# A change to a kernel

A Trainium2 kernel in raw Bass. Each change is traced through the code before it is run; then its result is given, and at the end why.

## The inputs

From the reference program:

~~~python
kernel_name = 'mk_conv_attn_hybrid_d2_conv_nhwc256_f9d7fa'
~~~

The reference program's inputs, by name, type and shape:

~~~text
x: float32 [4, 56, 56, 256]
L0_conv_Wq: float32 [256, 32]
L0_conv_bq: float32 [32]
L0_conv_Wk: float32 [256, 32]
L0_conv_bk: float32 [32]
L0_conv_Wv: float32 [256, 256]
L0_conv_bv: float32 [256]
L0_conv_rpb: float32 [8, 13, 13]
L0_conv_Wp: float32 [256, 256]
L0_conv_bp: float32 [256]
L1_attn_w_qkv: float32 [256, 768]
L1_attn_b_qkv: float32 [768]
L1_attn_w_out: float32 [256, 256]
L1_attn_b_out: float32 [256]
L1_ffn_gate_w: float32 [256, 8]
L1_ffn_gate_b: float32 [8]
L1_ffn_w1: float32 [8, 256, 1024]
L1_ffn_b1: float32 [8, 1024]
L1_ffn_w2: float32 [8, 1024, 256]
L1_ffn_b2: float32 [8, 256]
~~~

## The kernel

This version passes the check below. Parts that the changes do not touch are left out, as marked.

~~~python
from contextlib import ExitStack
import numpy as np
import concourse.bass as bass
from concourse import mybir
F32 = mybir.dt.float32
F32R = mybir.dt.float32r
U32 = mybir.dt.uint32
U8 = mybir.dt.uint8
ALU = mybir.AluOpType
ACT = mybir.ActivationFunctionType
AX_X = mybir.AxisListType.X
B, H, W, C = 4, 56, 56, 256
N = H * W
T = B * N
TT = 112
NT = N // TT
GW = 4 * TT
NG = N // GW
CC = C // 128
# ... lines 20 to 23 left out
HT = N // NH
TR = HT // H
QT = 29
CASES = (1, -1, -3, -5, -7)
EXP, FF = 8, 1024
CAP = -(-5 * T // (4 * EXP))
# ... lines 30 to 41 left out
        self.eng, self.sem, self.base, self.n = eng, sem, base, 0
    def after(self, instruction):
        self.n += 1
        instruction.then_inc(self.sem, 1)
        self.eng.wait_ge(self.sem, self.base + self.n)
def inverse_root(dve, ch, out, variance, eps, spread, rooted, n):
    dve.tensor_scalar(out, variance, eps, None, ALU.add).then_inc(spread, 1)
# ... lines 49 to 53 left out
def layer0_bias_tables(nc, A, S):
    with ExitStack() as ctx:
# ... lines 56 to 58 left out
        loaded = ctx.enter_context(nc.semaphore("rpb_loaded"))
        filled = ctx.enter_context(nc.semaphore("far_filled"))
        negated = ctx.enter_context(nc.semaphore("rpb_negated"))
        stored = ctx.enter_context(nc.semaphore("tables_filled"))
        placed = ctx.enter_context(nc.semaphore("rows_placed"))
# ... lines 64 to 66 left out
        def _(dve):
            dve.memset(far[:, :], FAR).then_inc(filled, 1)
            dve.wait_ge(loaded, 16)
            dve.tensor_scalar(rn[:, :], rp[:, :], -1.0, None, ALU.mult).then_inc(negated, 1)
# ... lines 71 to 103 left out
def layer0_project(nc, A, S):
    with ExitStack() as ctx:
        def sb(name, shape, dt=F32):
            return ctx.enter_context(nc.sbuf_tensor("p0_" + name, shape, dt))
        def sem(name):
            return ctx.enter_context(nc.semaphore("p0_" + name))
        idn = sb("idn", [TT, TT])
# ... lines 111 to 118 left out
        stats = sb("stats", [128, CC, NG, 6])
        mv = sb("mv", [128, CC, 2])
# ... lines 121 to 123 left out
        rstd = sb("rstd", [128, CC])
# ... lines 125 to 129 left out
        PS = ctx.enter_context(nc.psum_tensor("p0_ps", [128, 8, 512], F32))
        consts, loaded, turned, copied = sem("consts"), sem("loaded"), sem("turned"), sem("copied")
        stat, grouped, normed, chain = sem("stat"), sem("grouped"), sem("normed"), sem("chain")
# ... lines 133 to 138 left out
        def _(sp):
            for dst, src in ((idn[:, :], A["eye"][0:TT, 0:TT]), (blk[:, :], A["group_mean"]),
# ... lines 141 to 147 left out
                sp.dma_start(dst, src).then_inc(consts, 16)
            with sp.Fori(0, B) as b:
# ... lines 150 to 156 left out
                sp.sem_inc(image_done, 1)
        @block.tensor
        def _(pe):
            pe.wait_ge(consts, 144)
            with pe.Fori(0, B) as b:
                pe.wait_ge(loaded, (b + 1) * 16)
                for k in range(CC * NG):
                    g, c = divmod(k, CC)
                    if k >= 4:
                        pe.wait_ge(copied, b * (CC * NG) + k - 3)
# ... lines 167 to 169 left out
                    last.then_inc(turned, 1)
# ... lines 171 to 173 left out
                pe.wait_ge(normed, (b + 1) * CC)
# ... lines 175 to 190 left out
        def _(act):
            with act.Fori(0, B) as b:
                for k in range(CC * NG):
                    g, c = divmod(k, CC)
                    act.wait_ge(turned, b * (CC * NG) + k + 1)
                    act.activation(xT[:, c, GW * g:GW * g + GW], PS[:, k % 4, 0:GW], ACT.Copy).then_inc(copied, 1)
# ... lines 197 to 199 left out
        def _(dve):
            dve.memset(idle[:, :], 0.0)
            dve.wait_ge(consts, 144)
            with dve.Fori(0, B) as b:
                ch = Count(dve, chain, b * CHAIN)
                for k in range(CC * NG):
                    g, c = divmod(k, CC)
                    dve.wait_ge(copied, b * (CC * NG) + k + 1)
# ... lines 208 to 217 left out
                dve.tensor_tensor(vv[:, :], dd[:, :], mv[:, :, 1], ALU.add).then_inc(stat, 1)
                dve.wait_ge(grouped, b * 2 + 2)
                inverse_root(dve, ch, rstd[:, :], PS[:, 5, 0:CC], 1e-5, spread, rooted, b + 1)
                for c in range(CC):
                    dve.tensor_scalar(xT[:, c, :], xT[:, c, :], gm[:, c:c + 1], rstd[:, c:c + 1],
                                      ALU.subtract, ALU.mult).then_inc(normed, 1)
# ... lines 224 to 232 left out
                for j in range(NT):
                    dve.wait_ge(v_made, b * NT + j + 1)
                    dve.tensor_tensor(vs[:, j, :], PS[0:TT, 4 + j % 4, 0:C], bvb[:, :], ALU.add).then_inc(v_read, 1)
                assert ch.n == CHAIN
                dve.wait_ge(image_done, b + 1)
def layer0_attend(nc, A, S):
    with ExitStack() as ctx:
        def sb(name, shape, dt=F32):
            return ctx.enter_context(nc.sbuf_tensor("n0_" + name, shape, dt))
        def sem(name):
            return ctx.enter_context(nc.semaphore("n0_" + name))
        PAD = TR
        KW = 8 * W
# ... lines 246 to 250 left out
        idn = sb("idn", [TT, TT])
        bias = sb("bias", [TT, 4, 5, KW])
# ... lines 253 to 266 left out
        PS = ctx.enter_context(nc.psum_tensor("n0_ps", [128, 8, 512], F32))
        consts, zeroed, bias_done = sem("consts"), sem("zeroed"), sem("bias_done")
        bias_loaded = [sem("bias_loaded0"), sem("bias_loaded1")]
        loaded, queries_placed, keys_placed = sem("loaded"), sem("queries_placed"), sem("keys_placed")
        values_placed, scored, maxed = sem("values_placed"), sem("scored"), sem("maxed")
        exped, inverted, normed, turned = sem("exped"), sem("inverted"), sem("normed"), sem("turned")
        copied, mixed, out_read, stored = sem("copied"), sem("mixed"), sem("out_read"), sem("stored")
        steps = sem("steps")
# ... lines 275 to 277 left out
        def _(sp):
            def load(g, b, it):
                if it is not None:
                    sp.wait_ge(queries_placed, it)
                    sp.wait_ge(keys_placed, it)
                    sp.wait_ge(values_placed, it)
                for hh in range(4):
                    tok = g * (4 * HT) + hh * HT
                    for term in range(4):
                        rows = slice(32 * hh + 4 * term, 32 * hh + 4 * term + 4)
                        sp.dma_start(qn[rows, :, PAD:PAD + HT],
                                     S["qk0"][b, term // 2, 0:32, tok:tok + HT].rearrange("(s c) t -> c s t", c=LR))\
                          .then_inc(loaded, 16)
                        sp.dma_start(kn[rows, :, :].bitcast(F32),
                                     S["qk0"][b, (0, 1, 1, 0)[term], 32:64, tok:tok + HT]
                                     .rearrange("(s c) t -> c s t", c=LR)).then_inc(loaded, 16)
                for s in range(SUB):
                    src = S["v0"][b, g * (4 * HT):(g + 1) * (4 * HT), HD * s:HD * s + HD]
                    sp.dma_start(vn[14 * s:14 * s + 14, :, :], src.rearrange("(m t) d -> t m d", t=14))\
                      .then_inc(loaded, 16)
# ... lines 298 to 306 left out
            sp.sem_inc(stored, 16)
            sp.wait_ge(zeroed, 2)
            load(0, 0, None)
            sp.dma_start(idn[:, :], A["eye"][0:TT, 0:TT]).then_inc(consts, 16)
# ... lines 311 to 322 left out
        def _(pe):
            pe.wait_ge(consts, 16)
            with pe.Fori(0, 2 * B) as it:
                pe.wait_ge(keys_placed, it + 1)
                pe.wait_ge(queries_placed, it + 1)
                for n in range(4 * QT + MIX):
# ... lines 329 to 337 left out
                    if TURN <= n < U + TURN:
                        m = n - TURN
                        pe.wait_ge(normed, it * U + m + 1)
                        if m >= 3:
                            pe.wait_ge(copied, it * U + m - 2)
# ... lines 343 to 345 left out
                        last.then_inc(turned, 1)
                    if n >= MIX:
                        r, c = divmod(n - MIX, 4)
                        if c == 0:
                            pe.wait_ge(copied, it * U + 4 * r + 4)
# ... lines 351 to 363 left out
        def _(dve):
            def read_out(it, r):
# ... lines 366 to 368 left out
                t0, t1 = (7, 14) if r == 0 else (0, 7) if r == QT - 1 else (0, 14)
# ... lines 370 to 375 left out
            with dve.Fori(0, 2) as g:
# ... lines 377 to 382 left out
                dve.sem_inc(steps, 1)
                with dve.Fori(0, B) as b:
# ... lines 385 to 388 left out
                    for n in range(4 * (QT - 1) + READ + 1):
                        if n < U:
# ... lines 391 to 394 left out
                            dve.sem_inc(steps, 1)
# ... lines 396 to 399 left out
                        if NORM <= n < U + NORM:
                            m = n - NORM
                            dve.wait_ge(inverted, it * U + m + 1)
                            dve.tensor_scalar(P[:, m % NP, :], P[:, m % NP, :], rc[:, m % 8:m % 8 + 1], None,
                                              ALU.mult).then_inc(normed, 1)
# ... lines 405 to 411 left out
        def _(act):
            with act.Fori(0, 2 * B) as it:
                act.wait_ge(loaded, (it + 1) * NLOAD)
                act.activation(vt[:, :, :], vn[:, :, :], ACT.Copy).then_inc(values_placed, 1)
                for n in range(U + COPY):
                    if n < U:
                        act.wait_ge(maxed, it * U + n + 1)
                        if n >= NP:
                            act.wait_ge(turned, it * U + n - NP + 1)
                        act.activation(P[:, n % NP, :], sm[:, n % NSM, :], ACT.Exp, bias=mx[:, n % 8:n % 8 + 1],
                                       scale=-1.0, accum_out=rs[:, n % 8:n % 8 + 1]).then_inc(exped, 1)
                    if n >= COPY:
                        m = n - COPY
                        act.wait_ge(turned, it * U + m + 1)
                        if m >= NPT and m % 4 == 0:
                            act.wait_ge(mixed, it * QT + (m - NPT) // 4 + 1)
                        act.activation(PTs[:, m % NPT, :], PS[0:TT, BT + m % 3, 0:KW], ACT.Copy).then_inc(copied, 1)
                act.wait_ge(mixed, (it + 1) * QT)
        @block.gpsimd
        def _(pool):
            with pool.Fori(0, 2 * B) as it:
                pool.wait_ge(loaded, (it + 1) * NLOAD)
                pool.sem_inc(steps, 1)
                pool.tensor_copy(kp[:, :, :], kn[:, :, :]).then_inc(keys_placed, 1)
                pool.wait_ge(scored, (it + 1) * U)
def layer0_output(nc, A, S):
    with ExitStack() as ctx:
        def sb(name, shape, dt=F32):
            return ctx.enter_context(nc.sbuf_tensor("o0_" + name, shape, dt))
        def sem(name):
            return ctx.enter_context(nc.semaphore("o0_" + name))
        QB = 4
        idn = sb("idn", [TT, TT])
# ... lines 445 to 451 left out
        xn = sb("xn", [TT, 4, C])
        xT = sb("xT", [128, CC, N])
        stats = sb("stats", [TT, NT, 6])
        mv = sb("mv", [TT, NT, 2])
        rstd = sb("rstd", [TT, NT])
# ... lines 457 to 462 left out
        steps = sem("steps")
        PS = ctx.enter_context(nc.psum_tensor("o0_ps", [128, 8, 512], F32))
        consts, loaded, made, summed, normed = sem("consts"), sem("loaded"), sem("made"), sem("summed"), sem("normed")
        turned, copied, chain = sem("turned"), sem("copied"), sem("chain")
# ... lines 467 to 473 left out
        def _(sp):
            sp.dma_start(bqk[:, :], A["b_qkv"][0:2 * C].rearrange("(q p) -> p q", p=128),
                         allow_slow_non_contiguous=True).then_inc(consts, 16)
            for dst, src in ((idn[:, :], A["eye"][0:TT, 0:TT]),
# ... lines 478 to 481 left out
                sp.dma_start(dst, src).then_inc(consts, 16)
            with sp.Fori(0, B) as b:
                sp.dma_start(yT[:, :, :], S["y0T"][bass.ds(b * 2, 2)].rearrange("c p n -> p c n")).then_inc(loaded, 16)
# ... lines 485 to 487 left out
                for q in range(QB):
                    sp.wait_ge(qk_split, b * (QB * NG) + (q + 1) * NG)
                    sp.sem_inc(steps, 1)
# ... lines 491 to 494 left out
                sp.sem_inc(steps, 1)
# ... lines 496 to 500 left out
                for w in range(2):
                    sp.wait_ge(part_stored[w], (b + 1) * (QB * 16))
                    sp.sem_inc(steps, 1)
                sp.wait_ge(v_stored, (b + 1) * 64)
                sp.sem_inc(steps, 1)
                sp.wait_ge(t_stored, (b + 1) * 16)
                sp.sem_inc(image_done, 1)
        @block.tensor
        def _(pe):
            pe.wait_ge(consts, 96)
            with pe.Fori(0, B) as b:
                pe.wait_ge(loaded, (b + 1) * 32)
                for j in range(NT):
# ... lines 514 to 518 left out
                    last.then_inc(made, 1)
                for g in range(NG):
                    pe.wait_ge(normed, b * NT + 4 * g + 4)
                    if g >= 2:
                        pe.wait_ge(copied, b * (CC * NG) + 2 * g - 2)
                    for c in range(CC):
# ... lines 525 to 527 left out
                        last.then_inc(turned, 1)
                pe.wait_ge(copied, (b + 1) * (CC * NG))
# ... lines 530 to 547 left out
        def _(act):
            with act.Fori(0, B) as b:
                root(act, rstd[:, :], spread, rooted, b + 1)
                for k in range(CC * NG):
                    g, c = divmod(k, CC)
                    act.wait_ge(turned, b * (CC * NG) + k + 1)
                    act.activation(xT[:, c, GW * g:GW * g + GW], PS[:, 4 + k % 4, 0:GW], ACT.Copy).then_inc(copied, 1)
                act.wait_ge(image_done, b + 1)
        @block.vector
        def _(dve):
            dve.memset(idle[:, :], 0.0)
            dve.wait_ge(consts, 96)
            with dve.Fori(0, B) as b:
# ... lines 561 to 565 left out
                for j in range(NT):
                    dve.wait_ge(made, b * NT + j + 1)
                    dve.tensor_tensor(ts[:, j, :], PS[0:TT, j % 4, 0:C], ts[:, j, :], ALU.add).then_inc(summed, 1)
# ... lines 569 to 578 left out
                for j in range(NT):
                    if j >= 4:
                        dve.wait_ge(turned, b * (CC * NG) + 2 * (j // 4))
                    dve.tensor_scalar(xn[:, j % 4, :], ts[:, j, :], mv[:, j, 0:1], rstd[:, j:j + 1],
                                      ALU.subtract, ALU.mult).then_inc(normed, 1)
                for n in range(QB * NG):
# ... lines 585 to 587 left out
                    dve.tensor_scalar(t, PS[:, n % 4, 0:GW], bqk[:, q:q + 1], float(C) ** -0.5 if q < 2 else 1.0,
                                      ALU.add, ALU.mult).then_inc(qk_read, 1)
# ... lines 590 to 603 left out
def layer1_attend(nc, A, S):
    with ExitStack() as ctx:
        def sb(name, shape, dt=F32):
            return ctx.enter_context(nc.sbuf_tensor("a1_" + name, shape, dt))
        def sem(name):
            return ctx.enter_context(nc.semaphore("a1_" + name))
# ... lines 610 to 619 left out
        idn = sb("idn", [128, 128])
# ... lines 621 to 636 left out
        PS = ctx.enter_context(nc.psum_tensor("a1_ps", [128, 8, 512], F32))
        MAX, MIX, SUM = 3, 6, 7
        consts, cleared, loaded, head_loaded = sem("consts"), sem("cleared"), sem("loaded"), sem("head_loaded")
# ... lines 640 to 645 left out
        steps = sem("steps")
        CHAIN = 5
        KGROUPS = [(5 * u, min(5 * u + 5, KT)) for u in range(KT // 5)]
# ... lines 649 to 663 left out
        def _(sp):
# ... lines 665 to 669 left out
            def load_kv(m, u):
                t0, t1 = KGROUPS[u]
# ... lines 672 to 714 left out
            sp.dma_start(idn[:, :], A["eye"]).then_inc(consts, 16)
# ... lines 716 to 726 left out
        def _(pe):
# ... lines 728 to 735 left out
            def turn_maxima(m):
                pe.wait_ge(chain, m * CHAIN + 2)
                pe.transpose(PS[0:4 * KT, MAX + 1, 0:128], top[:, :], idn[:, :]).then_inc(top_turned, 1)
            def mix(q, n):
# ... lines 740 to 744 left out
                if rows < 128:
                    pe.sem_inc(steps, 1)
# ... lines 747 to 801 left out
            pe.wait_ge(consts, 16)
            pe.wait_ge(cleared, 3)
# ... lines 804 to 811 left out
        def _(dve):
# ... lines 813 to 833 left out
            def divide(q, j):
# ... lines 835 to 838 left out
                dve.tensor_tensor(yo[:, j % 2, :], y[:, j % 2, :], sums[:, :], ALU.mult).then_inc(divided, 1)
# ... lines 840 to 860 left out
            dve.memset(tops[:, :, :], 0.0).then_inc(cleared, 1)
            dve.memset(ones[:, :], 1.0).then_inc(cleared, 1)
            dve.memset(kp[96:98, :, :].bitcast(F32), 1.0).then_inc(cleared, 1)
# ... lines 864 to 910 left out
        def _(pool):
            with pool.Fori(0, QUADS) as q:
                for j in range(NG):
                    for u in range(PAIRS):
                        for pair in range(2):
# ... lines 916 to 921 left out
                            pool.tensor_tensor(added2[:, a % 6, :, :], P[:, (2 * n + pair) % (2 * RING), :, :],
                                               P[:, (2 * n + 2 + pair) % (2 * RING), :, :], ALU.add).then_inc(added, 1)
                pool.wait_ge(summed, (q + 1) * (SUMS * NG))
def layer1_output(nc, A, S):
    with ExitStack() as ctx:
        def sb(name, shape, dt=F32):
            return ctx.enter_context(nc.sbuf_tensor("o1_" + name, shape, dt))
        def sem(name):
            return ctx.enter_context(nc.semaphore("o1_" + name))
        idn = sb("idn", [TT, TT])
# ... lines 932 to 937 left out
        xn = sb("xn", [TT, 4, C])
        xT = sb("xT", [128, CC, N])
        stats = sb("stats", [TT, NT, 6])
        mv = sb("mv", [TT, NT, 2])
        rstd = sb("rstd", [TT, NT])
# ... lines 943 to 946 left out
        PS = ctx.enter_context(nc.psum_tensor("o1_ps", [128, 8, 512], F32))
        consts, loaded, made, summed, normed = sem("consts"), sem("loaded"), sem("made"), sem("summed"), sem("normed")
        turned, copied, chain, gated, gate_read = sem("turned"), sem("copied"), sem("chain"), sem("gated"), sem("gate_read")
# ... lines 950 to 953 left out
        def _(sp):
            for dst, src in ((idn[:, :], A["eye"][0:TT, 0:TT]),
# ... lines 956 to 958 left out
                             (gbb[:, :], A["gate_b"].rearrange("(a n) -> a n", a=1).to_broadcast([TT, EXP]))):
                sp.dma_start(dst, src).then_inc(consts, 16)
            sp.wait_ge(zeroed, 1)
            sp.dma_start(S["t1"][T:T + 1, :], zero[:, :]).then_inc(zero_stored, 16)
            sp.wait_ge(zero_stored, 16)
            with sp.Fori(0, B) as b:
                sp.dma_start(yT[:, :, :], S["y1T"][bass.ds(b * 2, 2)].rearrange("c p n -> p c n")).then_inc(loaded, 16)
                sp.dma_start(ts[:, :, :], S["t0"][b].rearrange("(j p) c -> p j c", p=TT)).then_inc(loaded, 16)
                sp.wait_ge(summed, (b + 1) * NT)
                sp.dma_start(S["t1"][bass.ds(b * N, N), :].rearrange("(j p) c -> p j c", p=TT), ts[:, :, :])\
# ... lines 969 to 971 left out
                sp.dma_start(S["logits"][:, bass.ds(b * NT, NT), :], lg[:, :, :]).then_inc(stored, 16)
                sp.wait_ge(stored, (b + 1) * 48)
                sp.sem_inc(image_done, 1)
        @block.tensor
        def _(pe):
            pe.wait_ge(consts, 80)
            with pe.Fori(0, B) as b:
                pe.wait_ge(loaded, (b + 1) * 32)
                for j in range(NT):
# ... lines 981 to 985 left out
                    last.then_inc(made, 1)
                for g in range(NG):
                    pe.wait_ge(normed, b * NT + 4 * g + 4)
                    if g >= 2:
                        pe.wait_ge(copied, b * (CC * NG) + 2 * g - 2)
                    for c in range(CC):
                        for u in range(4):
                            last = pe.transpose(PS[:, 4 + (2 * g + c) % 4, TT * u:TT * u + TT],
                                                xn[:, u, 128 * c:128 * c + 128], idn[:, :])
                        last.then_inc(turned, 1)
                pe.wait_ge(copied, (b + 1) * (CC * NG))
                for j in range(NT):
                    if j >= 4:
                        pe.wait_ge(gate_read, b * NT + j - 3)
                    for c in range(CC):
                        last = pe.matmul(PS[0:TT, j % 4, 0:EXP], xT[:, c, TT * j:TT * j + TT], gw[:, c, :],
# ... lines 1002 to 1005 left out
        def _(act):
            with act.Fori(0, B) as b:
                root(act, rstd[:, :], spread, rooted, b + 1)
                for k in range(CC * NG):
                    g, c = divmod(k, CC)
                    act.wait_ge(turned, b * (CC * NG) + k + 1)
                    act.activation(xT[:, c, GW * g:GW * g + GW], PS[:, 4 + k % 4, 0:GW], ACT.Copy).then_inc(copied, 1)
                act.wait_ge(image_done, b + 1)
        @block.vector
        def _(dve):
            dve.memset(zero[:, :], 0.0).then_inc(zeroed, 1)
            dve.memset(idle[:, :], 0.0)
            dve.wait_ge(consts, 80)
            with dve.Fori(0, B) as b:
                ch = Count(dve, chain, b * CHAIN)
                dve.wait_ge(loaded, (b + 1) * 32)
                for j in range(NT):
                    last = dve.tensor_tensor(ts[:, j, :], ts[:, j, :], bob[:, :], ALU.add)
                ch.after(last)
                for j in range(NT):
                    dve.wait_ge(made, b * NT + j + 1)
                    dve.tensor_tensor(ts[:, j, :], PS[0:TT, j % 4, 0:C], ts[:, j, :], ALU.add).then_inc(summed, 1)
                    if j >= 1:
                        dve.wait_ge(summed, b * NT + j)
                        dve.bn_stats(stats[:, j - 1, :], ts[:, j - 1, :])
                dve.wait_ge(summed, (b + 1) * NT)
                ch.after(dve.bn_stats(stats[:, NT - 1, :], ts[:, NT - 1, :]))
                dve.tensor_copy(idle[:, 1:2], idle[:, 0:1])
                for j in range(NT):
                    last = dve.bn_aggr(mv[:, j, :], stats[:, j, :])
                ch.after(last)
                inverse_root(dve, ch, rstd[:, :], mv[:, :, 1], 1e-5, spread, rooted, b + 1)
                for j in range(NT):
                    if j >= 4:
                        dve.wait_ge(turned, b * (CC * NG) + 2 * (j // 4))
                    dve.tensor_scalar(xn[:, j % 4, :], ts[:, j, :], mv[:, j, 0:1], rstd[:, j:j + 1],
                                      ALU.subtract, ALU.mult).then_inc(normed, 1)
                for j in range(NT):
                    dve.wait_ge(gated, b * NT + j + 1)
                    dve.tensor_tensor(lg[:, j, :], PS[0:TT, j % 4, 0:EXP], gbb[:, :], ALU.add).then_inc(gate_read, 1)
                assert ch.n == CHAIN
                dve.wait_ge(image_done, b + 1)
def route(nc, A, S):
    with ExitStack() as ctx:
        def sb(name, shape, dt=F32):
            return ctx.enter_context(nc.sbuf_tensor("r_" + name, shape, dt))
        def sem(name):
            return ctx.enter_context(nc.semaphore("r_" + name))
        J = B * NT
        HALF = J // 2 * EXP
        lg = sb("lg", [TT, J, EXP])
        e1 = sb("e1", [TT, J, EXP])
        e2 = sb("e2", [TT, J, EXP])
        hot = sb("hot", [TT, J, EXP])
        back = sb("back", [TT, EXP])
        first = sb("first", [TT, EXP])
# ... lines 1062 to 1069 left out
        slotu = sb("slotu", [TT, J], U32)
        before = sb("before", [TT, EXP, J])
# ... lines 1072 to 1075 left out
        PS = ctx.enter_context(nc.psum_tensor("r_ps", [128, 4, 512], F32))
        loaded, chain, told, counted, shifted = sem("loaded"), sem("chain"), sem("told"), sem("counted"), sem("shifted")
        exped, table_cleared, scattered = sem("exped"), sem("table_cleared"), sem("scattered")
        emptied, placed = sem("emptied"), sem("placed")
        block = ctx.enter_context(nc.Block())
        def over_experts(x):
            return x.unsqueeze(2).to_broadcast([TT, J, EXP])
        def over_tokens(x):
            return x.unsqueeze(1).to_broadcast([TT, J, EXP])
        @block.sync
        def _(sp):
# ... lines 1087 to 1089 left out
            sp.wait_ge(emptied, 2)
            sp.dma_start(S["table"].rearrange("(p a) b -> p a b", p=112), empty[:, :, :]).then_inc(table_cleared, 16)
            sp.wait_ge(table_cleared, 16)
        @block.gpsimd
        def _(pool):
            pool.memset(empty[:, :, 0], float(T)).then_inc(emptied, 1)
            pool.memset(empty[:, :, 1], 0.0).then_inc(emptied, 1)
            pool.wait_ge(table_cleared, 16)
            pool.wait_ge(placed, 1)
            for j in range(J):
                pool.indirect_dma_start(out=S["table"], out_offset=bass.IndirectOffsetOnAxis(ap=slotu[:, j:j + 1], axis=0),
                                        in_=rows[:, j, :], in_offset=None, bounds_check=SLOTS - 1,
                                        oob_is_err=False).then_inc(scattered, 16)
            pool.wait_ge(scattered, 16 * J)
# ... lines 1104 to 1108 left out
        def _(pe):
            pe.wait_ge(told, 1)
# ... lines 1111 to 1115 left out
        def _(dve):
# ... lines 1117 to 1122 left out
            ch.after(dve.tensor_scalar(e1[:, :, :], e2[:, :, :], 0.0, None, ALU.is_ge))
            dve.sem_inc(shifted, 1)
            ch.after(dve.tensor_tensor(e1[:, :, :], e1[:, :, :], over_tokens(back[:, :]), ALU.mult))
            ch.after(dve.tensor_reduce(place[:, :], e1[:, :, :], AX_X, ALU.max))
            dve.tensor_tensor(hot[:, :, :], over_tokens(back[:, :]), over_experts(place[:, :]), ALU.is_equal)\
               .then_inc(told, 1)
            dve.wait_ge(exped, 1)
            ch.after(dve.tensor_reduce(prob[:, :], e2[:, :, :], AX_X, ALU.add))
            dve.wait_ge(counted, 4)
            for half in range(2):
                last = dve.tensor_copy(e1[:, half * (J // 2):(half + 1) * (J // 2), :],
                                       PS[0:TT, 2 + half, 0:HALF].rearrange("p (j e) -> p j e", e=EXP))
            ch.after(last)
            for e in range(EXP):
                last = dve.tensor_tensor_scan(out=before[:, e, :], data0=e1[:, :, e], data1=zeros[:, :], initial=0.0,
                                              op0=ALU.add, op1=ALU.add)
            ch.after(last)
            ch.after(dve.tensor_tensor(e1[:, :, :], before[:, :, :].rearrange("p e j -> p j e"), e1[:, :, :],
                                       ALU.subtract))
            for half in range(2):
                part = e1[:, half * (J // 2):(half + 1) * (J // 2), :]
                last = dve.tensor_tensor(part, PS[0:TT, half, 0:HALF].rearrange("p (j e) -> p j e", e=EXP), part,
                                         ALU.add)
            ch.after(last)
            ch.after(dve.tensor_tensor(e2[:, :, :], e1[:, :, :], hot[:, :, :], ALU.mult))
            ch.after(dve.tensor_reduce(pos[:, :], e2[:, :, :], AX_X, ALU.add))
            ch.after(dve.tensor_tensor(e2[:, :, :], hot[:, :, :], over_tokens(first[:, :]), ALU.mult))
            ch.after(dve.tensor_reduce(slot[:, :], e2[:, :, :], AX_X, ALU.add))
            ch.after(dve.tensor_scalar(kept[:, :], pos[:, :], float(CAP), float(2 * SLOTS), ALU.is_gt, ALU.mult))
            ch.after(dve.tensor_tensor(slot[:, :], slot[:, :], pos[:, :], ALU.add))
            ch.after(dve.tensor_tensor(slot[:, :], slot[:, :], kept[:, :], ALU.add))
            ch.after(dve.tensor_scalar(slotu[:, :], slot[:, :], -1.0, None, ALU.add))
            ch.after(dve.reciprocal(rows[:, :, 1], prob[:, :]))
            dve.tensor_copy(rows[:, :, 0], token[:, :]).then_inc(placed, 1)
def experts(nc, A, S):
    with ExitStack() as ctx:
        def sb(name, shape, dt=F32):
            return ctx.enter_context(nc.sbuf_tensor("e_" + name, shape, dt))
        def sem(name):
            return ctx.enter_context(nc.semaphore("e_" + name))
        FB = FF // 128
        ST = (CAP + 127) // 128
# ... lines 1165 to 1177 stand in the diff
        rstd = sb("rstd", [128, ST])
        xT = sb("xT", [128, 2, CC, 512])
        hT = sb("hT", [128, FB, 512])
        y = sb("y", [128, 2, C])
        none = sb("none", [128, C])
        fin = sb("fin", [128, 2, C], U8)
        nan = sb("nan", [128, 2, C], U8)
        yf = sb("yf", [128, 2, C])
# ... lines 1186 to 1195 stand in the diff
        def size(t):
            return 128 if t < ST - 1 else STAIL
# ... lines 1198 to 1277 stand in the diff
                        act.wait_ge(turned, e * (CC * SG) + g * CC + c + 1)
                        act.activation(xT[:, g % 2, c, 0:width(g)], PS[:, c, 0:width(g)], ACT.Copy).then_inc(copied, 1)
                    if g >= 1:
                        act.wait_ge(made, e * ST + 4 * g)
                    for f in range(FB):
# ... lines 1283 to 1324 stand in the diff
                        last = dve.bn_aggr(mv[0:size(t), t, :], stats[0:size(t), t, :])
                    ch.after(last)
                    inverse_root(dve, ch, rstd[:, 4 * g:tiles[-1] + 1], mv[:, 4 * g:tiles[-1] + 1, 1], 1e-5,
                                 spread, rooted, e * SG + g + 1)
                    for t in tiles:
# ... lines 1330 to 1344 stand in the diff
    "bias": [NH, 5, TT, 8 * W],
    "qk0": [B, 2, 64, N],
    "v0": [B, N, C],
    "y0T": [2 * B, 128, N],
    "t0": [B, N, C],
    "q1": [2, 2 * B, 128, N],
    "k1": [2, 2 * B, 128, N],
    "v1": [2 * B, 128, KT, 128],
    "neg": [2, 4 * KT, 128],
    "y1T": [2 * B, 128, N],
    "t1": [T + 1, C],
    "logits": [TT, B * NT, EXP],
    "table": [SLOTS, 2],
}
INPUTS = {
    "x": "x", "L0_conv_Wq": "Wq0", "L0_conv_bq": "bq0", "L0_conv_Wk": "Wk0", "L0_conv_bk": "bk0",
    "L0_conv_Wv": "Wv0", "L0_conv_bv": "bv0", "L0_conv_rpb": "rpb", "L0_conv_Wp": "Wp0", "L0_conv_bp": "bp0",
    "L1_attn_w_qkv": "w_qkv", "L1_attn_b_qkv": "b_qkv", "L1_attn_w_out": "w_out", "L1_attn_b_out": "b_out",
    "L1_ffn_gate_w": "gate_w", "L1_ffn_gate_b": "gate_b", "L1_ffn_w1": "w1", "L1_ffn_b1": "b1",
    "L1_ffn_w2": "w2", "L1_ffn_b2": "b2",
}
def shape_constants():
    one = np.ones((128, 1), np.float32)
    group = C // 32
    return {
        "eye": np.eye(128, dtype=np.float32),
        "group_mean": np.kron(np.eye(128 // group, dtype=np.float32), np.full((group, group), 1.0 / group, np.float32)),
        "qk_scale": np.concatenate([one[:32] * np.float32(-HD ** -0.5), one[:32]]),
        "upper": np.triu(np.ones((TT, TT), np.float32)),
        "back": np.tile(np.arange(EXP, 0, -1, dtype=np.float32), (TT, 1)),
        "first": np.tile(np.arange(EXP, dtype=np.float32) * CAP, (TT, 1)),
        "token": np.arange(T, dtype=np.float32).reshape(B * NT, TT).T.copy(),
    }
def build(nc, A, S):
    A = dict(A)
    A["x"] = A["x"].rearrange("b h w c -> b (h w) c")
    A["out_rows"] = A["out"].rearrange("b h w c -> (b h w) c")
    A["out"] = A["out"].rearrange("b h w c -> b (h w) c")
    for stage in STAGES:
        stage(nc, A, S)
def kernel(**inputs):
# ... lines 1386 to 1388 left out
    arrays, A = {}, {}
# ... lines 1390 to 1392 left out
        A[short] = nc.dram_tensor("in_" + short, a.shape, mybir.dt.from_np(a.dtype), kind="ExternalInput").ap()
    A["out"] = nc.dram_tensor("result", (B, H, W, C), F32, kind="ExternalOutput").ap()
    S = {n: nc.dram_tensor("scratch_" + n, s, F32, kind="Internal").ap() for n, s in SCRATCH.items()}
# ... lines 1396 to 1398 left out
~~~

## The check

Each version is built for the chip and then run in the instruction-level simulator with its race detector on. The run must end, and the outputs must be finite and agree with the reference within bounds. A version can fail by a data race, a semaphore race, a deadlock, NaN or inf, wrong values, a read of memory that it has not written, or a refusal by the build. The simulator fills memory that was never written with NaN and refuses most reads of bytes that still belong to an earlier tile.

## Change 1, to the kernel above

~~~diff
--- before.py
+++ after.py
@@ -1165,13 +1165,13 @@
         STAIL = CAP - 128 * (ST - 1)
         SG = (ST + 3) // 4
         idn = sb("idn", [128, 128])
-        w1 = sb("w1", [128, CC, FF])
-        w2 = sb("w2", [128, FB, C])
-        b1 = sb("b1", [128, FB])
-        b2b = sb("b2b", [128, C])
-        tab = sb("tab", [128, ST, 2])
-        tok = sb("tok", [128, ST], U32)
-        xg = sb("xg", [128, ST, C])
+        w1 = sb("w1", [128, 2, CC, FF])
+        w2 = sb("w2", [128, 2, FB, C])
+        b1 = sb("b1", [128, 2, FB])
+        b2b = sb("b2b", [128, 2, C])
+        tab = sb("tab", [128, 2, ST, 2])
+        tok = sb("tok", [128, 2, ST], U32)
+        xg = sb("xg", [128, 2, ST, C])
         xn = sb("xn", [128, 4, C])
         stats = sb("stats", [128, ST, 6])
         mv = sb("mv", [128, ST, 2])
@@ -1186,10 +1186,11 @@
         idle = sb("idle", [128, 2])
         spread, rooted = sem("spread"), sem("rooted")
         PS = ctx.enter_context(nc.psum_tensor("e_ps", [128, 8, 512], F32))
-        consts, cleared, loaded, told, gathered = sem("consts"), sem("cleared"), sem("loaded"), sem("told"), sem("gathered")
+        consts, cleared, told, gathered = sem("consts"), sem("cleared"), sem("told"), sem("gathered")
+        loaded = [sem("loaded0"), sem("loaded1")]
         chain, normed, turned, copied = sem("chain"), sem("normed"), sem("turned"), sem("copied")
         hidden, relued, made, finished = sem("hidden"), sem("relued"), sem("made"), sem("finished")
-        read, expert_done = sem("read"), sem("expert_done")
+        read = sem("read")
         scattered = [sem("scattered0"), sem("scattered1")]
         steps = sem("steps")
         CHAIN = 3 * SG + 4 * ST
@@ -1198,80 +1199,106 @@
         def width(g):
             return min(512, CAP - 512 * g)
         block = ctx.enter_context(nc.Block())
+        def for_experts(engine, expert):
+            with engine.Fori(0, EXP // 2 - 1) as i:
+                expert(i, 0, True)
+                expert(i, 1, True)
+            expert(EXP // 2 - 1, 0, True)
+            expert(EXP // 2 - 1, 1, False)
         @block.sync
         def _(sp):
+            def load(e, p):
+                sp.dma_start(tab[:, p, 0:ST - 1, :],
+                             S["table"][bass.ds(e * CAP, 128 * (ST - 1)), :].rearrange("(t p) b -> p t b", p=128))\
+                  .then_inc(loaded[p], 16)
+                sp.dma_start(tab[0:STAIL, p, ST - 1, :], S["table"][bass.ds(e * CAP + 128 * (ST - 1), STAIL), :])\
+                  .then_inc(loaded[p], 16)
+                sp.dma_start(w1[:, p, :, :], A["w1"][e].rearrange("(c p) n -> p c n", p=128)).then_inc(loaded[p], 16)
+                sp.dma_start(w2[:, p, :, :], A["w2"][e].rearrange("(c p) n -> p c n", p=128)).then_inc(loaded[p], 16)
+                sp.dma_start(b1[:, p, :], A["b1"][e].rearrange("(c p) -> p c", p=128),
+                             allow_slow_non_contiguous=True).then_inc(loaded[p], 16)
+                sp.dma_start(b2b[:, p, :], A["b2"][bass.ds(e, 1), :].to_broadcast([128, C])).then_inc(loaded[p], 16)
             sp.dma_start(idn[:, :], A["eye"]).then_inc(consts, 16)
             sp.wait_ge(cleared, 1)
-            with sp.Fori(0, EXP) as e:
-                sp.dma_start(tab[:, 0:ST - 1, :],
-                             S["table"][bass.ds(e * CAP, 128 * (ST - 1)), :].rearrange("(t p) b -> p t b", p=128))\
-                  .then_inc(loaded, 16)
-                sp.dma_start(tab[0:STAIL, ST - 1, :], S["table"][bass.ds(e * CAP + 128 * (ST - 1), STAIL), :])\
-                  .then_inc(loaded, 16)
-                sp.dma_start(w1[:, :, :], A["w1"][e].rearrange("(c p) n -> p c n", p=128)).then_inc(loaded, 16)
-                sp.dma_start(w2[:, :, :], A["w2"][e].rearrange("(c p) n -> p c n", p=128)).then_inc(loaded, 16)
-                sp.dma_start(b1[:, :], A["b1"][e].rearrange("(c p) -> p c", p=128),
-                             allow_slow_non_contiguous=True).then_inc(loaded, 16)
-                sp.dma_start(b2b[:, :], A["b2"][bass.ds(e, 1), :].to_broadcast([128, C])).then_inc(loaded, 16)
-                for w in scattered:
-                    sp.wait_ge(w, (e + 1) * (8 * ST))
-                sp.sem_inc(expert_done, 1)
+            load(0, 0)
+            load(1, 1)
+            with sp.Fori(0, EXP // 2 - 1) as i:
+                for p in range(2):
+                    for w in scattered:
+                        sp.wait_ge(w, (2 * i + p + 1) * (8 * ST) + 16)
+                        sp.sem_inc(steps, 1)
+                    load(2 * i + p + 2, p)
+            for w in scattered:
+                sp.wait_ge(w, EXP * (8 * ST) + 16)
         @block.gpsimd
         def _(pool):
-            with pool.Fori(0, EXP) as e:
+            def gather(e, p):
                 pool.wait_ge(told, e + 1)
                 pool.sem_inc(steps, 1)
                 for t in range(ST):
-                    pool.indirect_dma_start(out=xg[0:size(t), t, :], out_offset=None, in_=S["t1"],
-                                            in_offset=bass.IndirectOffsetOnAxis(ap=tok[0:size(t), t:t + 1], axis=0))\
+                    pool.indirect_dma_start(out=xg[0:size(t), p, t, :], out_offset=None, in_=S["t1"],
+                                            in_offset=bass.IndirectOffsetOnAxis(ap=tok[0:size(t), p, t:t + 1], axis=0))\
                         .then_inc(gathered, 16)
+            def expert(i, p, more):
+                e = 2 * i + p
+                if more:
+                    gather(e + 1, 1 - p)
                 for t in range(ST):
                     pool.wait_ge(finished, e * ST + t + 1)
                     pool.sem_inc(steps, 1)
                     pool.indirect_dma_start(out=A["out_rows"],
-                                            out_offset=bass.IndirectOffsetOnAxis(ap=tok[0:size(t), t:t + 1], axis=0),
+                                            out_offset=bass.IndirectOffsetOnAxis(ap=tok[0:size(t), p, t:t + 1], axis=0),
                                             in_=yf[0:size(t), t % 2, :], in_offset=None, bounds_check=T - 1,
                                             oob_is_err=False).then_inc(scattered[t % 2], 16)
-                pool.wait_ge(expert_done, e + 1)
+            for w in scattered:
+                pool.sem_inc(w, 16)
+            gather(0, 0)
+            for_experts(pool, expert)
         @block.tensor
         def _(pe):
-            pe.wait_ge(consts, 16)
-            with pe.Fori(0, EXP) as e:
-                pe.wait_ge(loaded, (e + 1) * 96)
+            def turn(e, g):
+                tiles = range(4 * g, min(4 * g + 4, ST))
+                pe.wait_ge(normed, e * ST + tiles[-1] + 1)
+                for c in range(CC):
+                    if g >= 1:
+                        pe.wait_ge(copied, e * (CC * SG) + (g - 1) * CC + c + 1)
+                    for t in tiles:
+                        last = pe.transpose(PS[:, c, 128 * (t % 4):128 * (t % 4) + size(t)],
+                                            xn[0:size(t), t % 4, 128 * c:128 * c + 128],
+                                            idn[0:size(t), 0:size(t)])
+                    last.then_inc(turned, 1)
+            def expert(i, p, more):
+                e = 2 * i + p
+                pe.wait_ge(loaded[p], (i + 1) * 96)
+                turn(e, 0)
                 for g in range(SG):
                     tiles = range(4 * g, min(4 * g + 4, ST))
-                    pe.wait_ge(normed, e * ST + tiles[-1] + 1)
-                    for c in range(CC):
-                        if g >= 1:
-                            pe.wait_ge(copied, e * (CC * SG) + (g - 1) * CC + c + 1)
-                        for t in tiles:
-                            last = pe.transpose(PS[:, c, 128 * (t % 4):128 * (t % 4) + size(t)],
-                                                xn[0:size(t), t % 4, 128 * c:128 * c + 128],
-                                                idn[0:size(t), 0:size(t)])
-                        last.then_inc(turned, 1)
                     pe.wait_ge(copied, e * (CC * SG) + (g + 1) * CC)
                     for f in range(FB):
                         n = g * FB + f
                         if n >= 3:
                             pe.wait_ge(relued, e * (SG * FB) + n - 2)
                         for c in range(CC):
-                            last = pe.matmul(PS[:, 2 + n % 3, 0:width(g)], w1[:, c, 128 * f:128 * f + 128],
+                            last = pe.matmul(PS[:, 2 + n % 3, 0:width(g)], w1[:, p, c, 128 * f:128 * f + 128],
                                              xT[:, g % 2, c, 0:width(g)], start=(c == 0), stop=(c == CC - 1))
                         last.then_inc(hidden, 1)
+                    if g < SG - 1:
+                        turn(e, g + 1)
                     pe.wait_ge(relued, e * (SG * FB) + (g + 1) * FB)
                     for t in tiles:
-                        if t >= 2:
-                            pe.wait_ge(read, e * ST + t - 1)
+                        pe.wait_ge(read, e * ST + t + 1)
                         for f in range(FB):
                             last = pe.matmul(PS[0:size(t), 5 + t % 2, 0:C],
-                                             hT[:, f, 128 * (t % 4):128 * (t % 4) + size(t)], w2[:, f, :],
+                                             hT[:, f, 128 * (t % 4):128 * (t % 4) + size(t)], w2[:, p, f, :],
                                              start=(f == 0), stop=(f == FB - 1))
                         last.then_inc(made, 1)
-                pe.wait_ge(expert_done, e + 1)
+            pe.wait_ge(consts, 16)
+            for_experts(pe, expert)
         @block.scalar
         def _(act):
-            with act.Fori(0, EXP) as e:
-                act.wait_ge(loaded, (e + 1) * 96)
+            def expert(i, p, more):
+                e = 2 * i + p
+                act.wait_ge(loaded[p], (i + 1) * 96)
                 for g in range(SG):
                     root(act, rstd[:, 4 * g:min(4 * g + 4, ST)], spread, rooted, e * SG + g + 1)
                     for c in range(CC):
@@ -1283,42 +1310,45 @@
                         n = g * FB + f
                         act.wait_ge(hidden, e * (SG * FB) + n + 1)
                         act.activation(hT[:, f, 0:width(g)], PS[:, 2 + n % 3, 0:width(g)], ACT.Relu,
-                                       bias=b1[:, f:f + 1]).then_inc(relued, 1)
-                act.wait_ge(expert_done, e + 1)
+                                       bias=b1[:, p, f:f + 1]).then_inc(relued, 1)
+                act.wait_ge(made, (e + 1) * ST)
+            for_experts(act, expert)
         @block.vector
         def _(dve):
             dve.memset(idle[:, :], 0.0)
             dve.memset(mv[:, :, :], 0.0)
             dve.memset(none[:, :], 0.0)
-            dve.memset(tab[:, ST - 1, :], float(T)).then_inc(cleared, 1)
-            with dve.Fori(0, EXP) as e:
+            dve.memset(tab[:, :, ST - 1, :], float(T)).then_inc(cleared, 1)
+            dve.sem_inc(read, 2)
+            def tell(i, p):
+                dve.wait_ge(loaded[p], (i + 1) * 96)
+                dve.tensor_copy(tok[:, p, :], tab[:, p, :, 0]).then_inc(told, 1)
+            def expert(i, p, more):
+                e = 2 * i + p
                 ch = Count(dve, chain, e * CHAIN)
-                dve.wait_ge(loaded, (e + 1) * 96)
-                dve.tensor_copy(tok[:, :], tab[:, :, 0]).then_inc(told, 1)
                 def finish(t):
                     s = size(t)
                     y_, f_, n_, o_ = (v[0:s, t % 2, :] for v in (y, fin, nan, yf))
                     dve.wait_ge(made, e * ST + t + 1)
-                    dve.tensor_tensor(y_, PS[0:s, 5 + t % 2, 0:C], b2b[0:s, :], ALU.add).then_inc(read, 1)
-                    dve.wait_ge(read, e * ST + t + 1)
-                    ch.after(dve.tensor_scalar(y_, y_, tab[0:s, t, 1:2], None, ALU.mult))
+                    dve.tensor_tensor(y_, PS[0:s, 5 + t % 2, 0:C], b2b[0:s, p, :], ALU.add).then_inc(read, 1)
+                    dve.wait_ge(read, e * ST + t + 3)
+                    ch.after(dve.tensor_scalar(y_, y_, tab[0:s, p, t, 1:2], None, ALU.mult))
                     dve.tensor_scalar(f_, y_, 0.0, 0.0, ALU.mult, ALU.is_equal)
                     dve.tensor_tensor(n_, y_, y_, ALU.not_equal)
-                    if t >= 2:
-                        dve.wait_ge(scattered[t % 2], e * (8 * ST) + 16 * (t // 2))
+                    dve.wait_ge(scattered[t % 2], e * (8 * ST) + 16 * (t // 2) + 16)
                     ch.after(dve.tensor_scalar(o_, y_, -1.0e4, 1.0e4, ALU.max, ALU.min))
                     dve.tensor_copy(idle[:, 1:2], idle[:, 0:1])
                     ch.after(dve.copy_predicated(o_, n_, none[0:s, :]))
                     dve.tensor_copy(idle[:, 1:2], idle[:, 0:1])
                     ch.after(dve.copy_predicated(o_, f_, y_))
-                    dve.tensor_tensor(o_, o_, xg[0:s, t, :], ALU.add).then_inc(finished, 1)
+                    dve.tensor_tensor(o_, o_, xg[0:s, p, t, :], ALU.add).then_inc(finished, 1)
                 for g in range(SG):
                     tiles = range(4 * g, min(4 * g + 4, ST))
                     for t in tiles:
                         s = size(t)
                         if t == 0:
                             dve.wait_ge(gathered, (e + 1) * (16 * ST))
-                        last = dve.bn_stats(stats[0:s, t, :], xg[0:s, t, :])
+                        last = dve.bn_stats(stats[0:s, t, :], xg[0:s, p, t, :])
                     ch.after(last)
                     dve.tensor_copy(idle[:, 1:2], idle[:, 0:1])
                     for t in tiles:
@@ -1330,15 +1360,18 @@
                         s = size(t)
                         if g >= 1:
                             dve.wait_ge(turned, e * (CC * SG) + g * CC)
-                        dve.tensor_scalar(xn[0:s, t % 4, :], xg[0:s, t, :], mv[0:s, t, 0:1], rstd[0:s, t:t + 1],
+                        dve.tensor_scalar(xn[0:s, t % 4, :], xg[0:s, p, t, :], mv[0:s, t, 0:1], rstd[0:s, t:t + 1],
                                           ALU.subtract, ALU.mult).then_inc(normed, 1)
                     if g >= 1:
                         for t in range(4 * g - 4, 4 * g):
                             finish(t)
+                    if g == 1 and more:
+                        tell(i + p, 1 - p)
                 for t in range(4 * SG - 4, ST):
                     finish(t)
                 assert ch.n == CHAIN, ch.n
-                dve.wait_ge(expert_done, e + 1)
+            tell(0, 0)
+            for_experts(dve, expert)
 STAGES = (layer0_bias_tables, layer0_project, layer0_attend, layer0_output, layer1_attend, layer1_output, route, experts)
 SCRATCH = {
     "toeplitz": [W, NH * RPB, W],
~~~

### Trace

1. Hunks in order.
 - Hunk 1: `w1, w2, b1, b2b, tab, tok, xg` gain a second slot indexed by `p`.
 - Hunk 2: `loaded` becomes a pair, and `expert_done` goes.
 - Hunk 3: `for_experts` runs `Fori(0, 3)` with two experts per trip, plus two experts unrolled. SP prefetches with `load`. Pool gets `gather`, called one expert ahead, and presets both `scattered` by 16. PE gets `turn`, called one group early, and waits on `read` with a bias of 2. ACT takes `loaded[p]`.
 - Hunk 4: ACT's tail wait becomes `made`. DVE presets `read` by 2, gets `tell`, and the scattered wait in `finish` is biased by 16.
 - Hunk 5: DVE calls `tell` for the next expert at g == 1, and the `expert_done` wait goes.

2. Constants. T = 4·3136 = 12544, CAP = 62720/32 = 1960, ST = 16, STAIL = 40, SG = 4, FB = 8. So `8 * ST` is 128, which is eight scatters of 16 per parity and expert.

3. Space. The doubled buffers per partition are w1 16384, w2 16384, b1 64, b2b 2048, tab 256, tok 128 and xg 32768 bytes. With idn, xn, xT, hT, y, none, fin, nan, yf and the small tiles the sum is near 104 KB. The Trainium skill's SBUF page leaves about 208 KiB usable, so there is room.

4. Slot indices. Expert e = 2i+p. The next expert has slot 1-p, and its trip number is i for p = 0 and i+1 for p = 1, so `tell(i + p, 1 - p)` names it correctly. For e = 0 it waits for `loaded[1]` ≥ 96, met by `load(1, 1)`. For e = 1 it waits for `loaded[0]` ≥ 192, met by `load(2, 0)`. The last expert, 7, has `more` False. Six DMAs of 16 give 96 per load.

5. Can `load(2, 0)` overwrite slot 0 while expert 0 reads it? SP first waits for both `scattered` ≥ 128+16 = 144. That needs all sixteen scatters, each behind its `finished`, which is behind the PE, ACT and DVE work on that tile. The chain covers w1, w2, b1, b2b, tab and tok. The reload is ordered.

6. First reads. `dve.memset(tab[:, :, ST - 1, :], float(T))` fills both slots' tail columns before `cleared`, and SP waits for `cleared` before loading. Columns 0 to 14 come from the load, and `tell` waits for the load before copying to `tok`. Every byte of `tok[:, p, :]` is written before `gather`, because `gather` waits for `told`.

7. Does the shared `gathered` mix two experts? DVE's wait for expert e is `gathered` ≥ (e+1)·256. The gathers of e+1 need `told` ≥ e+2, which DVE increments only after passing that wait. No mixing is possible.

8. PE order in expert 0. `turn(0, 0)` needs normed ≥ 4. The g = 0 matmuls need copied ≥ 2. `turn(0, 1)` needs normed ≥ 8, which DVE gives in its g = 1 pass before any `finish`. It waits copied ≥ 1 and then ≥ 2 before reusing PSUM banks 0 and 1. The w2 matmuls then wait for `read` ≥ 1, 2, 3, 4 for t = 0..3. The preset 2 opens t = 0 and 1; t = 2 needs one real `finish`. Bank 5 + t % 2 is thus reused only after its reader.

9. ACT at g = 1 copies banks 0 and 1, then waits for made ≥ 4 before rewriting hT. `made` 3 and 4 need `finish(0)` and `finish(1)` to raise `read` to 3 and 4. Neither of those needs hT for g = 1, so this part has no cycle of its own.

10. The output ring. Pool's `pool.sem_inc(w, 16)` puts both `scattered` at 16. In `finish(t)` of expert 0, `dve.wait_ge(scattered[t % 2], e * (8 * ST) + 16 * (t // 2) + 16)` asks for 16 at t = 0 and 1, which the preset meets. At t = 2 it asks `scattered[0]` ≥ 32, and at t = 3 `scattered[1]` ≥ 32. The preset supplies 16 of each, so t = 2 needs the completed scatter of tile 0. The bias keeps the old meaning for t ≥ 2.

11. Can Pool issue that scatter by then? Pool's stream is: presets, `gather(0, 0)` (told ≥ 1, met by `tell(0, 0)`), then `expert(0, 0, True)`. Its first statement is `if more:` / `gather(e + 1, 1 - p)`, which starts with `pool.wait_ge(told, e + 1)` for the argument e+1 = 1, so told ≥ 2. The scatter loop comes after it in the same stream.

12. Who raises `told` to 2? Only `tell`, on DVE. The first call is before the loop and gives 1. The second stands in expert 0 at `if g == 1 and more:`, placed after `for t in range(4 * g - 4, 4 * g):` / `finish(t)`, that is after `finish(0)` to `finish(3)`. DVE therefore reaches it only past the waits of t = 2 and t = 3.

13. Closing the circle. DVE stands in `finish(2)` at `scattered[0]` ≥ 32 with the value 16. Pool stands in `gather(1, 1)` at `told` ≥ 2 with the value 1. Does anything else raise either semaphore? `scattered` is incremented only by the preset and by Pool's scatters; `told` only by `tell`. Both streams run their waits in program order, and the diff prints every line between. No third party can free either one.

14. Does another fault come earlier? Up to `finish(2)` of expert 0 the accesses are ordered by `gathered`, `normed`, `turned`, `copied`, `hidden`, `relued`, `made` and `read`, among others. The presets cannot be mistaken: `scattered` ≥ 16 can be met before any scatter only by the preset. The indirect DMAs and operands keep their form, with one more fixed index.

15. Ranking. The cycle between Pool's early gather and DVE's late `tell` is certain on every schedule, in the first expert, with slots of only two `yf` tiles against four calls of `finish`. No ordering or space fault was found before it. The forecast is a run that stops with DVE at `scattered[0]` and Pool at `told`, with PE, ACT and SP then waiting behind them.

Verdict before the run: it deadlocks (chance of passing: 3 in 100).

### Result

The version deadlocked.

~~~text
DeadlockException: Deadlock detected!
simulate(): machine quiescent with 7 timeline(s) still parked — deadlock:
  Core 0: PL waits for DVE, DVE waits for PL.
  The program has branches, so an instruction said to be still to come may never run.
  Core 0: PL is stuck at I-29257 (EventSemaphore, just before kernel.py:1239): e_told (Sem216) is 1 and must be >= 2. DVE I-32003 (TensorCopy, kernel.py:1325) would add 1, but comes 25 instructions after I-31956, where DVE is stuck; 2 more instructions would add to it.
  Core 0: DVE is stuck at I-31956 (TensorScalarPtr, kernel.py:1339): e_scattered0 (Sem229) is 16 and must be >= 32. PL I-29314 (DMACopy, kernel.py:1249) would add 16, but comes 36 instructions after I-29257, where PL is stuck; 31 more instructions would add to it.
  Core 0: SP is stuck at I-29114 (EventSemaphore, just before kernel.py:1211): e_scattered0 (Sem229) is 16 and must be >= 144. PL I-29314 (DMACopy, kernel.py:1249) would add 16, but comes 36 instructions after I-29257, where PL is stuck; 31 more instructions would add to it.
  Core 0: PE is stuck at I-29971 (RegisterAlu, just before kernel.py:1266): e_normed (Sem221) is 8 and must be >= 12. DVE I-31839 (TensorScalarPtr, kernel.py:1363) adds 1 on each pass of its loop, and DVE is stuck in that loop at I-31956; 63 more instructions would add to it.
  Core 0: ACT is stuck at I-31310 (Activation, kernel.py:53): e_spread (Sem212) is 2 and must be >= 3. DVE I-31829 (TensorScalarPtr, kernel.py:48) adds 1 on each pass of its loop, and DVE is stuck in that loop at I-31956; 15 more instructions would add to i
~~~

## Trying a fix

Steps 10 to 13 found this fault. PL at kernel.py:1239 is `gather(1, 1)` with e_told at 1 of 2; DVE at kernel.py:1339 is `finish(2)` with e_scattered0 at 16 of 32. The repair must place `tell` ahead of the finishes, which keeps Pool's early gather.

~~~diff
--- before.py
+++ after.py
@@ -1363,9 +1363,9 @@
                         dve.tensor_scalar(xn[0:s, t % 4, :], xg[0:s, p, t, :], mv[0:s, t, 0:1], rstd[0:s, t:t + 1],
                                           ALU.subtract, ALU.mult).then_inc(normed, 1)
+                    if g == 1 and more:
+                        tell(i + p, 1 - p)
                     if g >= 1:
                         for t in range(4 * g - 4, 4 * g):
                             finish(t)
-                    if g == 1 and more:
-                        tell(i + p, 1 - p)
                 for t in range(4 * SG - 4, ST):
                     finish(t)
~~~

`told` reaches e+2 before any `finish` of expert e, so Pool can pass its gather and issue the scatters. The moved wait needs the load of e+1, which rests on the scatters of e-1 only; all of those stand earlier in Pool's stream, so no new cycle appears. Slot 1-p is free by then, and counts and space stay the same. The remaining risk is an ordering fault across experts that the early stop hid, now that `expert_done` is gone. Chance of passing: 87 in 100.

The patched version stopped with an error in the simulator.

~~~text
RuntimeError: Attempt to update semaphore #229 e_scattered0 in software dma but it must start at 0 and instead its value is 16
~~~

### A second try, on top of the first

The run stopped with another error and reports no deadlock; the first fault appears gone, and one that it hid now shows. The message says `e_scattered0` must start at 0 for a software DMA, yet holds 16. Pool's `pool.sem_inc(w, 16)`, added by change 1, gives both `scattered` that 16 before the first scatter. That scatter is issued by Pool, so it is a software DMA. The Trainium skill's page "DMA: Bandwidth & Descriptors" also asks for 0 at first DMA use. A repair must drop the preset and the matching 16 in all three waits, two on SP and one in `finish`. Each then counts the same scatters; for expert 0, t = 0 and 1 the threshold is 0, met at once. `read` is raised by compute only and keeps its preset.

~~~diff
--- before.py
+++ after.py
@@ -1226,9 +1226,9 @@
                 for p in range(2):
                     for w in scattered:
-                        sp.wait_ge(w, (2 * i + p + 1) * (8 * ST) + 16)
+                        sp.wait_ge(w, (2 * i + p + 1) * (8 * ST))
                         sp.sem_inc(steps, 1)
                     load(2 * i + p + 2, p)
             for w in scattered:
-                sp.wait_ge(w, EXP * (8 * ST) + 16)
+                sp.wait_ge(w, EXP * (8 * ST))
         @block.gpsimd
         def _(pool):
@@ -1251,6 +1251,4 @@
                                             in_=yf[0:size(t), t % 2, :], in_offset=None, bounds_check=T - 1,
                                             oob_is_err=False).then_inc(scattered[t % 2], 16)
-            for w in scattered:
-                pool.sem_inc(w, 16)
             gather(0, 0)
             for_experts(pool, expert)
@@ -1336,5 +1334,5 @@
                     dve.tensor_scalar(f_, y_, 0.0, 0.0, ALU.mult, ALU.is_equal)
                     dve.tensor_tensor(n_, y_, y_, ALU.not_equal)
-                    dve.wait_ge(scattered[t % 2], e * (8 * ST) + 16 * (t // 2) + 16)
+                    dve.wait_ge(scattered[t % 2], e * (8 * ST) + 16 * (t // 2))
                     ch.after(dve.tensor_scalar(o_, y_, -1.0e4, 1.0e4, ALU.max, ALU.min))
                     dve.tensor_copy(idle[:, 1:2], idle[:, 0:1])
~~~

Both `scattered` now start at 0 and rise only by Pool's scatters. SP asks for 128 per finished expert, 1024 at the end, which eight scatters per parity and expert supply. `finish` still waits for every earlier scatter of its parity, across experts too. The new risk is a wait whose threshold is 0 in expert 0, which should pass at once. An ordering fault across experts could still be hidden, since the last run stopped at the first scatter's semaphore. Chance of passing: 86 in 100.

The patched version passed the check.

The pass confirms that both faults are gone together: the cycle between Pool and DVE, and the preset on `scattered`. The second patch was not run without the first, and the patched version was not run on a chip. The patch cures the fault and adds no order: without preset and bias, each wait counts the same scatters. It gives up only the preset of `scattered`; the double slots, the early gather and the early `turn` stay.

## Why change 1 failed

The deciding rule comes from the code: each stream meets its waits in program order, so a signal that stands after a wait cannot help to free it. Before the change, DVE raised `told` at the head of each expert and Pool gathered for that same expert, so no gather waited on a later signal. A chip would hang too; the Trainium skill's page on debugging hangs lists an unsatisfiable set of semaphore waits as a cause.

The second fault has its own rule: a semaphore that a software DMA raises must be 0 at its first use by such a DMA. The simulator's message says so of a software DMA, and the DMA page cited in the second try of any DMA. Before the change `scattered` kept it, since only scatters raised it and `finish` skipped its wait for t < 2.

The trace in hindsight. Steps 10 to 13 decided the first fault: the preset serves only t = 0 and 1, Pool's early gather stands before its scatters, and `tell` stands after `finish(3)`. Step 5's 144 and step 15's queue of PE, ACT and SP also hold.

Steps 10 and 14 weighed the preset of `scattered` only as a count. Neither asked whether a semaphore that a software DMA raises may start at 16, and the first try showed that the simulator refuses it. That fault did not come earlier: in the failing version Pool never reached a scatter. Step 14's claim about ordering was tested further by the patched version, which passed to the end.

To carry over. When a software pipeline moves one engine's prefetch ahead of its own output work, check that the signal the prefetch waits for is raised before the signalling engine first waits for that output; count how many output slots it can fill before it blocks. Before presetting a semaphore to open those slots, check what raises it: one that a software DMA increments has to start at 0.
